# A change to a kernel

A Trainium2 kernel in Tile for eight cores. Each change is traced through the code before it is run; then its result is given, and at the end why.

## The inputs

From the reference program:

~~~python
kernel_name = 'mk_seq_preln_d1_jaxref_r8_f59ed2'
_drawn_inputs = setup_float32
def setup_float32(seed: int=0):
    np.random.seed(seed)
    _w = jnp.asarray
    def _L0_attn_setup():
        import jax, jax.numpy as jnp
        import numpy as np
        NUM_HEADS = 16
        def _stablemax3_s(x):
            pos = 1.0 + x * (1.0 + 0.5 * x * (1.0 + x / 3.0))
            neg = 1.0 / (1.0 - x * (1.0 - 0.5 * x * (1.0 - x / 3.0)))
            return jnp.where(x >= 0, pos, neg)
        def stablemax3(logits, axis=-1):
            logits = logits - jnp.max(logits, axis=axis, keepdims=True)
            s = _stablemax3_s(logits)
            return s / jnp.sum(s, axis=axis, keepdims=True)
        key = jax.random.key(0)
        k1, k2, k3 = jax.random.split(key, 3)
        B, S, D = (2, 256, 128)
        x = jax.random.normal(k1, (B, S, D), dtype=jnp.float32)
        w_qkv = jax.random.normal(k2, (3 * D, D), dtype=jnp.float32) * 0.02
        w_out = jax.random.normal(k3, (D, D), dtype=jnp.float32) * 0.02
        b_out = jnp.zeros((D,), dtype=jnp.float32)
        return {'x': x, 'w_qkv': w_qkv, 'w_out': w_out, 'b_out': b_out}
    _L0_attn_in = _L0_attn_setup()
    def _L0_ffn_setup():
        import jax, jax.numpy as jnp
        import numpy as np
        B, S, D, F, E, K = (4, 256, 128, 512, 4, 2)
        key = jax.random.key(0)
        k = jax.random.split(key, 6)
        x = jax.random.normal(k[0], (B, S, D), jnp.float32)
        router_w = jax.random.normal(k[1], (D, E), jnp.float32) * D ** (-0.5)
        router_b = jnp.zeros((E,), jnp.float32)
        w1 = jax.random.normal(k[2], (E, D, F), jnp.float32) * 0.02
        w3 = jax.random.normal(k[3], (E, D, F), jnp.float32) * 0.02
        w2 = jax.random.normal(k[4], (E, F, D), jnp.float32) * 0.02
        return {'x': x, 'router_w': router_w, 'router_b': router_b, 'w1': w1, 'w3': w3, 'w2': w2}
    _L0_ffn_in = _L0_ffn_setup()
    _d = {'L0_attn_x': _L0_attn_in['x'], 'L0_attn_w_qkv': _L0_attn_in['w_qkv'], 'L0_attn_w_out': _L0_attn_in['w_out'], 'L0_attn_b_out': _L0_attn_in['b_out'], 'L0_ffn_router_w': _L0_ffn_in['router_w'], 'L0_ffn_router_b': _L0_ffn_in['router_b'], 'L0_ffn_w1': _L0_ffn_in['w1'], 'L0_ffn_w3': _L0_ffn_in['w3'], 'L0_ffn_w2': _L0_ffn_in['w2']}
    _x0 = _d['L0_attn_x']
    _d['L0_attn_x'] = jax.random.normal(jax.random.fold_in(jax.random.key(0), 1), (32, 256, 128), dtype=_x0.dtype)
    del _x0
    return _d
def setup_float32(seed=0):
    import zlib
    import numpy as np
    out = dict(_drawn_inputs(seed))
    spreads = {'L0_attn_b_out': (0.0, 0.1), 'L0_ffn_router_b': (0.0, 0.8)}
    factors = {'L0_attn_w_qkv': 8.0,
     'L0_attn_w_out': 8.0,
     'L0_ffn_router_w': 8.0,
     'L0_ffn_w1': 6.373,
     'L0_ffn_w3': 6.343,
     'L0_ffn_w2': 6.352}
    for name, (base, spread) in spreads.items():
        noise = np.random.default_rng([zlib.crc32(name.encode()), seed]).standard_normal(out[name].shape)
        drawn = base * np.exp(spread * noise) if base else spread * noise
        out[name] = jnp.asarray(drawn.astype(out[name].dtype))
    for name, factor in factors.items():
        out[name] = (out[name] * factor).astype(out[name].dtype)
    return out
def setup_inputs():
    return {k: jnp.asarray(v).astype(jnp.bfloat16) for k, v in setup_float32(0).items()}
~~~

## The kernel

This version passes the check below. Lines that stand in the diff are not repeated here, as marked.

~~~python
# ... lines 1 to 3 stand in the diff
from concourse.masks import make_identity
# ... lines 5 to 25 stand in the diff
        pb = st.enter_context(tc.psum_pool(name="pbig", bufs=1))
        pm = st.enter_context(tc.psum_pool(name="pmisc", bufs=1))
        V, S, P, G = nc.vector, nc.scalar, nc.tensor, nc.gpsimd
        every = [cp.tile([128, 8, 256], BF, name=f"every{b}") for b in range(NB)]
        cc = st.enter_context(
# ... lines 31 to 275 stand in the diff
                cc.wait_inc(sems[b], inc, acquire=[every[b][:]])
# ... lines 277 to 288 stand in the diff
~~~

## The check

Each version is built for the chip and then run in the instruction-level simulator with its race detector on. The run must end, and the outputs must be finite and agree with the reference within bounds. A version can fail by a data race, a semaphore race, a deadlock, NaN or inf, wrong values, a read of memory that it has not written, or a refusal by the build. The simulator fills memory that was never written with NaN and refuses most reads of bytes that still belong to an earlier tile. Tile gives a tile its slot at its first write; tiles of one tag take their slots in the order in which the code first writes them, while other ready work may be reordered; a deadlock over slots is found when the kernel is built.

## Change 1, to the kernel above

~~~diff
--- before.py
+++ after.py
@@ -1,3 +1,4 @@
+from contextlib import ExitStack
 import concourse.bass as bass
 import concourse.tile as tile
 from concourse import mybir
@@ -5,21 +6,26 @@
 A = mybir.AluOpType
 F = mybir.ActivationFunctionType
 AX = mybir.AxisListType
+ET = mybir.EngineType
 BF = mybir.dt.bfloat16
+F16 = mybir.dt.float16
 F32 = mybir.dt.float32
+I32 = mybir.dt.int32
 EPS = 1e-5
 SCALE = 8.0 ** -0.5
 ROOT = 0.5960716379833215
 QC = 3.0 + 0.75 * ROOT * ROOT
+SH_HI = 1.595703125
+SH_LO = 1.0 + ROOT - SH_HI
 NB = 4
 GROUP = 2
+NT = GROUP * 256
 def input_shard_spec():
     return {"L0_attn_x": (("core_a", "core_b", "hbm"), None, None)}
 def kernel(tc, ins, outs):
     nc = tc.nc
     x_d = ins["L0_attn_x"]
     out_d = outs[0]
-    from contextlib import ExitStack
     with ExitStack() as st:
         cp = st.enter_context(tc.sbuf_pool(name="const", bufs=1))
         wp = st.enter_context(tc.sbuf_pool(name="work", bufs=2))
@@ -31,245 +37,318 @@
             tc.collective(replica_groups=[list(range(8))], shared_outs=[e[:] for e in every], sems=NB)
         )
         sems = cc.sems
+        xs = [cp.tile([128, 2, 128], BF, name=f"x{b}") for b in range(NB)]
+        wqkv = cp.tile([128, 3, 128], BF, name="wqkv")
+        wo = cp.tile([128, 128], BF, name="wo")
+        bo = cp.tile([1, 128], BF, name="bo")
+        rw = cp.tile([128, 4], BF, name="rw")
+        rb = cp.tile([1, 4], BF, name="rb")
+        w1 = cp.tile([128, 4, 512], BF, name="w1")
+        w3 = cp.tile([128, 4, 512], BF, name="w3")
+        w2 = cp.tile([128, 16, 128], BF, name="w2")
+        def loadx(b):
+            nc.sync.dma_start(out=xs[b][:], in_=x_d[b].rearrange("(p c) d -> p c d", c=2))
+        loadx(0)
+        nc.sync.dma_start(out=wqkv[:], in_=ins["L0_attn_w_qkv"].rearrange("(k r) d -> r k d", k=3))
+        for b in range(1, NB):
+            loadx(b)
+        nc.sync.dma_start(out=wo[:], in_=ins["L0_attn_w_out"][:, :])
+        nc.sync.dma_start(out=bo[:], in_=ins["L0_attn_b_out"][None, :])
+        nc.sync.dma_start(out=rw[:], in_=ins["L0_ffn_router_w"][:, :])
+        nc.sync.dma_start(out=rb[:], in_=ins["L0_ffn_router_b"][None, :])
+        nc.sync.dma_start(out=w1[:], in_=ins["L0_ffn_w1"].rearrange("e d f -> d e f"))
+        nc.sync.dma_start(out=w3[:], in_=ins["L0_ffn_w3"].rearrange("e d f -> d e f"))
+        nc.sync.dma_start(out=w2[:], in_=ins["L0_ffn_w2"].rearrange("e (c f) d -> f (e c) d", f=128))
+        st.enter_context(tc.manual_schedule(engines={ET.DVE, ET.Activation}))
         S.preload_act_table_set("natural_log_exp_and_others")
-        xs = []
-        for b in range(NB):
-            t = cp.tile([128, 2, 128], BF, name=f"x{b}")
-            nc.sync.dma_start(out=t[:], in_=x_d[b].rearrange("(p c) d -> p c d", c=2))
-            xs.append(t)
-        wqkv = cp.tile([128, 3, 128], BF, name="wqkv")
-        S.dma_start(out=wqkv[:], in_=ins["L0_attn_w_qkv"].rearrange("(k r) d -> r k d", k=3))
-        wo = cp.tile([128, 128], BF, name="wo")
-        S.dma_start(out=wo[:], in_=ins["L0_attn_w_out"][:, :])
-        bo = cp.tile([1, 128], BF, name="bo")
-        S.dma_start(out=bo[:], in_=ins["L0_attn_b_out"][None, :])
-        rw = cp.tile([128, 4], BF, name="rw")
-        S.dma_start(out=rw[:], in_=ins["L0_ffn_router_w"][:, :])
-        rb = cp.tile([1, 4], BF, name="rb")
-        S.dma_start(out=rb[:], in_=ins["L0_ffn_router_b"][None, :])
-        w1 = cp.tile([128, 4, 512], BF, name="w1")
-        nc.sync.dma_start(out=w1[:], in_=ins["L0_ffn_w1"].rearrange("e d f -> d e f"))
-        w3 = cp.tile([128, 4, 512], BF, name="w3")
-        nc.sync.dma_start(out=w3[:], in_=ins["L0_ffn_w3"].rearrange("e d f -> d e f"))
-        w2 = cp.tile([128, 16, 128], BF, name="w2")
-        nc.sync.dma_start(out=w2[:], in_=ins["L0_ffn_w2"].rearrange("e (c f) d -> f (e c) d", f=128))
         ident = cp.tile([128, 128], BF, name="ident")
         make_identity(nc, ident[:])
+        ident16 = cp.tile([128, 128], F16, name="ident16")
+        V.tensor_copy(ident16[:], ident[:])
         ones = cp.tile([1, 128], BF, name="ones")
         V.memset(ones[:], 1.0)
-        masks = cp.tile([128, 4], F32, name="masks")
-        V.tensor_reduce(out=masks[:], in_=ident[:].rearrange("p (g j e) -> p j g e", g=4, j=4), axis=AX.XY, op=A.add)
-        sel4 = cp.tile([128, 4], F32, name="sel4")
-        V.tensor_reduce(
-            out=sel4[:], in_=ident[:].rearrange("p (g u r j) -> p j g u r", g=4, u=4, r=2, j=4)[:, :, :, 0, :], axis=AX.XY, op=A.add
-        )
-        sel = cp.tile([128, 4, 128], BF, name="sel")
-        V.tensor_copy(sel[:], sel4[:].unsqueeze(2).to_broadcast([128, 4, 128]))
-        mms = [cp.tile([128, 2, 4, 32], BF, name=f"mm{i}") for i in range(2)]
-        for m in mms:
-            G.memset(m[:], 0.0)
-        vaugs = [cp.tile([128, 2, 16, 9], BF, name=f"vaug{i}") for i in range(2)]
-        for v in vaugs:
-            G.memset(v[:], 1.0)
-        tie = cp.tile([128, 4, 4], F32, name="tie")
-        V.memset(tie[:], 0.0)
-        for e in range(1, 4):
-            V.memset(tie[:, e, 0:e], 1.0)
         epst = cp.tile([128, 1], F32, name="epst")
         V.memset(epst[:], EPS)
         sqb = cp.tile([128, 1], F32, name="sqb")
         V.memset(sqb[:], -1.5 * ROOT)
-        qcb = cp.tile([128, 1], F32, name="qcb")
+        masks = cp.tile([128, 4], F32, name="masks")
+        sel6 = cp.tile([128, 4], F32, name="sel6")
+        selc = cp.tile([128, 4], F32, name="selc")
+        sel = cp.tile([128, 4, 128], F16, name="sel")
+        mms = [cp.tile([128, 2, 4, 32], F16, name=f"mm{i}") for i in range(2)]
+        for m in mms:
+            G.memset(m[:], 0.0)
+            G.memset(m[:, :, :, 4:6], 1.0)
+        vaugs = [cp.tile([128, 2, 16, 9], F16, name=f"vaug{i}") for i in range(NB)]
+        for v in vaugs:
+            G.memset(v[:], 1.0)
+        tie = cp.tile([128, GROUP * 2, 4, 4], F32, name="tie")
+        G.memset(tie[:], 0.0)
+        for e in range(1, 4):
+            G.memset(tie[:, :, e, 0:e], 1.0)
         wT = cp.tile([128, 4, 128], BF, name="wT")
-        wps = pm.tile([128, 4, 128], BF, name="wps", tag="misc", bufs=1)
-        for k in range(3):
-            P.transpose(wps[:, k, :], wqkv[:, k, :], ident[:])
-        P.transpose(wps[:, 3, :], wo[:], ident[:])
-        V.tensor_copy(wT[:], wps[:])
-        def layernorm(src_ps, dst, tagn):
-            mv = wp.tile([128, 2, 2], F32, name="mv", tag=tagn + "mv")
+        def misc(shape, dt, name):
+            return pm.tile(shape, dt, name=name, tag="misc", bufs=1)
+        def consts():
+            V.tensor_reduce(out=masks[:], in_=ident[:].rearrange("p (g j e) -> p j g e", g=4, j=4), axis=AX.XY, op=A.add)
+            V.tensor_scalar(out=masks[:], in0=masks[:], scalar1=-SCALE, scalar2=None, op0=A.mult)
+            iv = ident[:].rearrange("p (g r) -> p r g", g=4)
+            V.tensor_reduce(out=sel6[:], in_=iv[:, 0:4, :], axis=AX.X, op=A.add)
+            V.tensor_reduce(out=selc[:, 0:2], in_=iv[:, 4:6, :], axis=AX.X, op=A.add)
+            V.tensor_scalar(out=selc[:, 2:3], in0=selc[:, 0:1], scalar1=SH_HI, scalar2=None, op0=A.mult)
+            V.scalar_tensor_tensor(out=selc[:, 3:4], in0=selc[:, 1:2], scalar=SH_LO, in1=selc[:, 2:3], op0=A.mult, op1=A.add)
+            V.tensor_scalar(out=sel6[:], in0=sel6[:], scalar1=selc[:, 3:4], scalar2=None, op0=A.add)
+            V.tensor_copy(sel[:], sel6[:].unsqueeze(2).to_broadcast([128, 4, 128]))
+        def weights_T():
+            wps = misc([128, 4, 128], BF, "wps")
+            for k in range(3):
+                P.transpose(wps[:, k, :], wqkv[:, k, :], ident[:])
+            S.copy(wT[:, 0:3], wps[:, 0:3])
+        def wo_T():
+            wps = misc([128, 128], BF, "wps2")
+            P.transpose(wps[:], wo[:], ident[:])
+            S.copy(wT[:, 3], wps[:])
+        mvs1 = cp.tile([128, NB, 2, 2], F32, name="mvs1")
+        rs1 = cp.tile([128, NB, 2], F32, name="rs1")
+        def stats(src, mv):
+            st6 = wp.tile([128, 2, 6], F32, name="st6", bufs=3)
             for c in range(2):
-                st6 = wp.tile([128, 6], F32, name="st6", tag=tagn + "st6")
-                V.bn_stats(out=st6[:], in_=src_ps[:, c, :])
-                V.bn_aggr(out=mv[:, c, :], in_=st6[:])
-            rs = wp.tile([128, 2], F32, name="rs", tag=tagn + "rs")
-            S.activation(rs[:], mv[:, :, 1], F.Ln, bias=epst[:])
-            S.activation(rs[:], rs[:], F.Exp, scale=-0.5)
+                V.bn_stats(out=st6[:, c], in_=src[:, c, :])
             for c in range(2):
-                V.tensor_scalar(
-                    out=dst[:, c, :], in0=src_ps[:, c, :], scalar1=mv[:, c, 0:1], scalar2=rs[:, c : c + 1], op0=A.subtract, op1=A.mult
+                V.bn_aggr(out=mv[:, c, :], in_=st6[:, c])
+        def rstd_act(dst, var):
+            S.activation(dst, var, F.Ln, bias=epst[:])
+            S.activation(dst, dst, F.Exp, scale=-0.5)
+        def rstd_newton(dst, var, n):
+            ve = wp.tile([128, n], F32, name="ve", tag="nve")
+            h = wp.tile([128, n], F32, name="nh", tag="nh")
+            y2 = wp.tile([128, n], F32, name="ny2", tag="ny2")
+            V.tensor_scalar(out=ve[:], in0=var, scalar1=EPS, scalar2=None, op0=A.add)
+            V.tensor_scalar(out=h[:].bitcast(I32), in0=ve[:].bitcast(I32), scalar1=1, scalar2=None, op0=A.logical_shift_right)
+            V.tensor_scalar(out=dst.bitcast(I32), in0=h[:].bitcast(I32), scalar1=-1.0, scalar2=float(0x5F3759DF), op0=A.mult, op1=A.add)
+            for _ in range(3):
+                V.tensor_tensor(out=y2[:], in0=dst, in1=dst, op=A.mult)
+                V.scalar_tensor_tensor(out=y2[:], in0=y2[:], scalar=-0.5, in1=ve[:], op0=A.mult, op1=A.mult)
+                V.scalar_tensor_tensor(out=dst, in0=y2[:], scalar=1.5, in1=dst, op0=A.add, op1=A.mult)
+        def normalize(eng, src, dst, mv, rs):
+            for c in range(2):
+                eng.tensor_scalar(
+                    out=dst[:, c, :], in0=src[:, c, :], scalar1=mv[:, c, 0:1], scalar2=rs[:, c : c + 1], op0=A.subtract, op1=A.mult
                 )
-        def transpose2(src, dst, eng):
-            tp = pm.tile([128, 2, 128], BF, name="tp", tag="misc", bufs=1)
-            for c in range(2):
-                P.transpose(tp[:, c, :], src[:, c, :], ident[:])
-            if eng is S:
-                S.copy(dst[:], tp[:])
-            else:
-                V.tensor_copy(dst[:], tp[:])
-        qTs, kms = {}, {}
-        def pre(b):
-            xn = wp.tile([128, 2, 128], BF, name="xn")
-            layernorm(xs[b], xn, "l1")
-            xnT = wp.tile([128, 2, 128], BF, name="xnT")
-            transpose2(xn, xnT, V)
-            qk = pm.tile([128, 2, 256], F32, name="qk", tag="misc", bufs=1)
-            for k in range(2):
-                P.matmul(qk[:, k, :], lhsT=wT[:, k, :], rhs=xnT[:].rearrange("p c t -> p (c t)"), start=True, stop=True)
-            qT = wp.tile([128, 256], BF, name="qT")
-            S.copy(qT[:], qk[:, 0, :])
-            kT = wp.tile([128, 256], BF, name="kT")
-            S.mul(kT[:], qk[:, 1, :], -SCALE)
-            km = wp.tile([128, 4, 256], BF, name="km")
+        def transp(src_list, out_ps):
+            for i, s in enumerate(src_list):
+                P.transpose(out_ps[:, i, :], s, ident16[:])
+        qks, kms = {}, {}
+        def pre_stages(b, first):
+            d = {}
+            def s_norm():
+                d["xn"] = wp.tile([128, 2, 128], F16, name="xn")
+                normalize(V if first else G, xs[b], d["xn"], mvs1[:, b], rs1[:, b])
+            def s_T():
+                tp = misc([128, 2, 128], F16, "tp")
+                transp([d["xn"][:, c, :] for c in range(2)], tp)
+                d["xnT"] = wp.tile([128, 2, 128], F16, name="xnT")
+                (S.copy if first else V.tensor_copy)(d["xnT"][:], tp[:])
+            def s_qk():
+                qk = misc([128, 2, 256], F32, "qk")
+                for k in range(2):
+                    P.matmul(qk[:, k, :], lhsT=wT[:, k, :], rhs=d["xnT"][:].rearrange("p c t -> p (c t)"), start=True, stop=True)
+                qks[b] = cp.tile([128, 2, 256], F16, name=f"qk{b}")
+                S.copy(qks[b][:], qk[:])
+            def s_km():
+                kms[b] = cp.tile([128, 4, 256], F16, name=f"km{b}")
+                for j in range(4):
+                    (V if first and j % 2 == 0 else G).tensor_scalar(
+                        out=kms[b][:, j, :], in0=qks[b][:, 1, :], scalar1=masks[:, j : j + 1], scalar2=0.0, op0=A.mult, op1=A.add
+                    )
+            def s_v():
+                vps = misc([128, 2, 128], F32, "vps")
+                for c in range(2):
+                    P.matmul(vps[:, c, :], lhsT=d["xnT"][:, c, :], rhs=wT[:, 2, :], start=True, stop=True)
+                S.copy(vaugs[b][:, :, :, 0:8], vps[:].rearrange("p c (h e) -> p c h e", e=8))
+            return [s_norm, s_T, s_qk, s_km, s_v]
+        def a_half(n, sc):
+            b, g = divmod(n, 4)
+            r = slice(32 * g, 32 * g + 32)
+            a = pb.tile([128, 4, 256], F32, name="a", tag="a", bufs=1)
             for j in range(4):
-                G.tensor_scalar(out=km[:, j, :], in0=kT[:], scalar1=masks[:, j : j + 1], scalar2=0.0, op0=A.mult, op1=A.add)
-            vps = pm.tile([128, 2, 128], F32, name="vps", tag="misc", bufs=1)
-            for c in range(2):
-                P.matmul(vps[:, c, :], lhsT=xnT[:, c, :], rhs=wT[:, 2, :], start=True, stop=True)
-            va = vaugs[b % 2]
-            V.tensor_copy(va[:, :, :, 0:8], vps[:].rearrange("p c (h e) -> p c h e", e=8))
-            qTs[b], kms[b] = qT, km
-        mxs = {}
-        def amax(b):
-            qT, km = qTs[b], kms[b]
-            mx = wp.tile([128, 2, 4, 4], F32, name="mx")
-            for sc in range(2):
-                for g in range(4):
-                    r = slice(32 * g, 32 * g + 32)
-                    a = pb.tile([128, 4, 256], F32, name="a", tag="a", bufs=1)
-                    for j in range(4):
-                        P.matmul(a[:, j, :], lhsT=qT[r, sc * 128 : sc * 128 + 128], rhs=km[r, j, :], start=True, stop=True, tile_position=(32 * g, 0))
-                    V.tensor_reduce(out=mx[:, sc, g, :], in_=a[:], axis=AX.X, op=A.min, negate=True)
-            mm = mms[b % 2]
-            V.tensor_scalar(out=mm[:, :, :, 0:4], in0=mx[:], scalar1=1.0 + ROOT, scalar2=None, op0=A.add)
-            for sc in range(2):
-                V.scalar_tensor_tensor(
-                    out=mm[:, sc, :, 4:8], in0=mx[:, sc], scalar=1.0 + ROOT, in1=mm[:, sc, :, 0:4], op0=A.add, op1=A.subtract
-                )
-            mT = wp.tile([128, 256], BF, name="mT")
-            tp = pm.tile([128, 2, 128], BF, name="tp", tag="misc", bufs=1)
-            for c in range(2):
-                P.transpose(tp[:, c, :], mm[:, c].rearrange("p g r -> p (g r)"), ident[:])
-            V.tensor_copy(mT[:], tp[:].rearrange("p c t -> p (c t)"))
-            mxs[b] = mT
-        x2Ts, xgTs, oTs = {}, {}, {}
-        def attn(b):
-            qT, km, mT, va = qTs[b], kms[b], mxs[b], vaugs[b % 2]
-            pv = pm.tile([128, 2, 16, 9], F32, name="pv", tag="pv", bufs=1)
-            for g in range(4):
-                r = slice(32 * g, 32 * g + 32)
-                r8 = slice(32 * g, 32 * g + 8)
-                u = wp.tile([128, 2, 4, 256], BF, name="u")
-                for t in range(2):
-                    z = pb.tile([128, 4, 256], F32, name="z", tag="z", bufs=2)
-                    for j in range(4):
-                        P.matmul(z[:, j, :], lhsT=sel[r8, j, :], rhs=mT[r8, :], start=(j % 2 == 0), stop=False, tile_position=(32 * g, 0))
-                        P.matmul(z[:, j, :], lhsT=km[r, j, t * 128 : t * 128 + 128], rhs=qT[r, :], start=False, stop=(j % 2 == 1), tile_position=(32 * g, 0))
-                    w = wp.tile([128, 4, 256], BF, name="w", bufs=3)
-                    S.activation(w[:], z[:], F.Square, bias=sqb[:])
-                    V.scalar_tensor_tensor(
-                        out=u[:, t].rearrange("p j s -> p (j s)"), in0=w[:].rearrange("p j s -> p (j s)"), scalar=QC,
-                        in1=z[:].rearrange("p j s -> p (j s)"), op0=A.add, op1=A.mult,
-                    )
-                L = wp.tile([128, 2, 4, 256], F32, name="L")
-                S.activation(L[:], u[:], F.Ln)
-                p = wp.tile([128, 2, 4, 256], BF, name="p")
-                S.activation(p[:], L[:], F.Exp, scale=-1.0)
-                for j in range(4):
-                    h = 4 * g + j
-                    for sc in range(2):
-                        for t in range(2):
-                            first = g == 0 and j == 0 and sc == 0 and t == 0
-                            last = g == 3 and j == 3 and sc == 1 and t == 1
-                            P.matmul(pv[:, sc, h, :], lhsT=p[:, t, j, sc * 128 : sc * 128 + 128], rhs=va[:, t, h, :], start=first, stop=last)
-            rc = wp.tile([128, 2, 16], F32, name="rc")
-            V.reciprocal(rc[:], pv[:, :, :, 8])
-            o = wp.tile([128, 2, 128], BF, name="o")
-            V.tensor_tensor(
-                out=o[:].rearrange("p c (h e) -> p c h e", e=8), in0=pv[:, :, :, 0:8],
-                in1=rc[:].unsqueeze(3).to_broadcast([128, 2, 16, 8]), op=A.mult,
+                P.matmul(a[:, j, :], lhsT=qks[b][r, 0, sc * 128 : sc * 128 + 128], rhs=kms[b][r, j, :], start=True, stop=True, tile_position=(32 * g, 0))
+            V.tensor_reduce(out=mms[b % 2][:, sc, g, 0:4], in_=a[:], axis=AX.X, op=A.min, negate=True)
+        mTs = {}
+        def m_T(ns):
+            b = ns[0] // 4
+            gs = [n % 4 for n in ns]
+            tp = misc([128, 2, 128], F16, "mtp")
+            transp([mms[b % 2][:, c].rearrange("p g r -> p (g r)") for c in range(2)], tp)
+            mT = wp.tile([128, 2, 128], F16, name="mT", bufs=4)
+            lo, hi = 32 * gs[0], 32 * gs[-1] + 32
+            S.copy(mT[lo:hi], tp[lo:hi])
+            for n in ns:
+                mTs[n] = mT
+        ws, us, Ls, ps, zs, pvs = {}, {}, {}, {}, {}, {}
+        def z_sq(n, t):
+            b, g = divmod(n, 4)
+            r = slice(32 * g, 32 * g + 32)
+            r6 = slice(32 * g, 32 * g + 6)
+            z = pb.tile([128, 4, 256], F32, name="z", tag="z", bufs=2)
+            for j in range(4):
+                P.matmul(z[:, j, :], lhsT=sel[r6, j, :], rhs=mTs[n][r6].rearrange("p c s -> p (c s)"), start=(j % 2 == 0), stop=False, tile_position=(32 * g, 0))
+                P.matmul(z[:, j, :], lhsT=kms[b][r, j, t * 128 : t * 128 + 128], rhs=qks[b][r, 0, :], start=False, stop=(j % 2 == 1), tile_position=(32 * g, 0))
+            w = wp.tile([128, 4, 256], BF, name="w", bufs=3)
+            S.activation(w[:], z[:], F.Square, bias=sqb[:])
+            zs[t], ws[t] = z, w
+        def z_stt(n, t):
+            if t == 0:
+                us[n] = wp.tile([128, 2, 1024], F32, name="u")
+            V.scalar_tensor_tensor(
+                out=us[n][:, t], in0=ws[t][:].rearrange("p j s -> p (j s)"), scalar=QC,
+                in1=zs[t][:].rearrange("p j s -> p (j s)"), op0=A.add, op1=A.mult,
             )
-            oT = wp.tile([128, 2, 128], BF, name="oT", bufs=GROUP + 1)
-            transpose2(o, oT, S)
-            oTs[b] = oT
-            x2 = pm.tile([128, 2, 128], F32, name="x2", tag="misc", bufs=1)
-            resid(x2, b, True)
-            xn2 = wp.tile([128, 2, 128], BF, name="xn2")
-            layernorm(x2, xn2, "l2")
-            gb = b % GROUP
-            if gb == 0:
-                x2Ts[b // GROUP] = wp.tile([128, GROUP, 256], BF, name="x2T", bufs=2)
-                xgTs[b // GROUP] = wp.tile([128, 4, GROUP, 256], BF, name="xgT", bufs=2)
-            x2T, xgT = x2Ts[b // GROUP], xgTs[b // GROUP]
-            transpose2(xn2, x2T[:, gb].rearrange("p (c t) -> p c t", c=2), S)
-            lg = pm.tile([128, 2, 4], F32, name="lg", tag="misc", bufs=1)
-            for c in range(2):
-                P.matmul(lg[:, c, :], lhsT=x2T[:, gb, c * 128 : c * 128 + 128], rhs=rw[:], start=(c == 0), stop=False)
-                P.matmul(lg[:, c, :], lhsT=ones[:], rhs=rb[:], start=False, stop=(c == 1))
-            l = wp.tile([128, 2, 4], F32, name="l")
-            V.tensor_copy(l[:], lg[:])
-            m1 = wp.tile([128, 2], F32, name="m1")
-            V.tensor_reduce(out=m1[:], in_=l[:], axis=AX.X, op=A.max)
-            le = wp.tile([128, 2, 4], F32, name="le")
-            V.tensor_tensor(out=le[:], in0=l[:], in1=m1[:].unsqueeze(2).to_broadcast([128, 2, 4]), op=A.subtract)
-            S.activation(le[:], le[:], F.Exp)
-            dd = wp.tile([128, 2, 4, 4], F32, name="dd")
-            rk = wp.tile([128, 2, 4, 4], F32, name="rk")
-            for c in range(2):
-                V.tensor_tensor(
-                    out=dd[:, c], in0=l[:, c].unsqueeze(1).to_broadcast([128, 4, 4]),
-                    in1=l[:, c].unsqueeze(2).to_broadcast([128, 4, 4]), op=A.subtract,
-                )
-                V.scalar_tensor_tensor(out=rk[:, c], in0=dd[:, c], scalar=0.0, in1=tie[:], op0=A.is_equal, op1=A.mult)
-                V.scalar_tensor_tensor(out=rk[:, c], in0=dd[:, c], scalar=0.0, in1=rk[:, c], op0=A.is_gt, op1=A.add)
-            rank = wp.tile([128, 2, 4], F32, name="rank")
-            V.tensor_reduce(out=rank[:], in_=rk[:], axis=AX.X, op=A.add)
-            ge = wp.tile([128, 2, 4], F32, name="ge")
-            V.scalar_tensor_tensor(out=ge[:], in0=rank[:], scalar=1.5, in1=le[:], op0=A.is_lt, op1=A.mult)
-            gs = wp.tile([128, 2], F32, name="gs")
-            V.tensor_reduce(out=gs[:], in_=ge[:], axis=AX.X, op=A.add)
-            V.reciprocal(gs[:], gs[:])
-            gate = wp.tile([128, 2, 4], F32, name="gate")
-            V.tensor_tensor(out=gate[:], in0=ge[:], in1=gs[:].unsqueeze(2).to_broadcast([128, 2, 4]), op=A.mult)
-            xg = wp.tile([128, 2, 4, 128], BF, name="xg")
-            for c in range(2):
-                for e in range(4):
-                    G.tensor_scalar(out=xg[:, c, e, :], in0=xn2[:, c, :], scalar1=gate[:, c, e : e + 1], scalar2=0.0, op0=A.mult, op1=A.add)
-            gt = pm.tile([128, 4, 2, 128], BF, name="gt", tag="misc", bufs=1)
-            for e in range(4):
-                for c in range(2):
-                    P.transpose(gt[:, e, c, :], xg[:, c, e, :], ident[:])
-            V.tensor_copy(xgT[:, :, gb], gt[:].rearrange("p e c t -> p e (c t)"))
+        def ln(n):
+            L = wp.tile([128, 2, 1024], F32, name="L")
+            S.activation(L[:], us[n][:], F.Ln)
+            Ls[n] = L
+        def ex(n):
+            p = wp.tile([128, 2, 4, 256], F16, name="p")
+            S.activation(p[:].rearrange("p t j s -> p t (j s)"), Ls[n][:], F.Exp, scale=-1.0)
+            b, g = divmod(n, 4)
+            if g == 0:
+                pvs[b] = pm.tile([128, 2, 16, 9], F32, name="pv", tag="pv", bufs=1)
+            pv = pvs[b]
+            for j in range(4):
+                h = 4 * g + j
+                for sc in range(2):
+                    for t in range(2):
+                        first = g == 0 and j == 0 and sc == 0 and t == 0
+                        last = g == 3 and j == 3 and sc == 1 and t == 1
+                        P.matmul(pv[:, sc, h, :], lhsT=p[:, t, j, sc * 128 : sc * 128 + 128], rhs=vaugs[b][:, t, h, :], start=first, stop=last)
+        oTs, xn2s, x2Ts, xgTs, gates = {}, {}, {}, {}, {}
         def resid(ps, b, last):
             for c in range(2):
                 P.matmul(ps[:, c, :], lhsT=ident[:], rhs=xs[b][:, c, :], start=(c == 0), stop=False)
                 P.matmul(ps[:, c, :], lhsT=oTs[b][:, c, :], rhs=wT[:, 3, :], start=False, stop=False)
                 P.matmul(ps[:, c, :], lhsT=ones[:], rhs=bo[:], start=False, stop=(last and c == 1))
-        def ffn(q):
-            x2T, xgT = x2Ts[q], xgTs[q]
-            NT = GROUP * 256
-            hg = wp.tile([128, 16, NT], BF, name="hg", bufs=1)
-            for e in range(4):
-                for f2 in range(2):
-                    h1 = pb.tile([128, 2, NT], F32, name="h1", tag="a", bufs=1)
-                    h3 = pb.tile([128, 2, NT], F32, name="h3", tag="z", bufs=2)
-                    for i in range(2):
-                        fs = slice((f2 * 2 + i) * 128, (f2 * 2 + i) * 128 + 128)
-                        P.matmul(h1[:, i, :], lhsT=w1[:, e, fs], rhs=x2T[:].rearrange("p b t -> p (b t)"), start=True, stop=True)
-                    for i in range(2):
-                        fs = slice((f2 * 2 + i) * 128, (f2 * 2 + i) * 128 + 128)
-                        P.matmul(h3[:, i, :], lhsT=w3[:, e, fs], rhs=xgT[:, e].rearrange("p b t -> p (b t)"), start=True, stop=True)
-                    s1 = wp.tile([128, 2, NT], BF, name="s1", bufs=2)
-                    S.activation(s1[:], h1[:], F.Silu)
-                    k0 = e * 4 + f2 * 2
-                    V.tensor_tensor(out=hg[:, k0 : k0 + 2, :], in0=s1[:], in1=h3[:], op=A.mult)
+        def post_stages(b):
+            d = {}
+            q, gb = divmod(b, GROUP)
+            def s1():
+                d["rc"] = wp.tile([128, 2, 16], F32, name="rc")
+                V.reciprocal(d["rc"][:], pvs[b][:, :, :, 8])
+            def s2():
+                d["o"] = wp.tile([128, 2, 128], F16, name="o")
+                V.tensor_tensor(
+                    out=d["o"][:].rearrange("p c (h e) -> p c h e", e=8), in0=pvs[b][:, :, :, 0:8],
+                    in1=d["rc"][:].unsqueeze(3).to_broadcast([128, 2, 16, 8]), op=A.mult,
+                )
+            def s3():
+                tp = misc([128, 2, 128], F16, "tp")
+                transp([d["o"][:, c, :] for c in range(2)], tp)
+                oTs[b] = cp.tile([128, 2, 128], F16, name=f"oT{b}")
+                S.copy(oTs[b][:], tp[:])
+            def s4():
+                d["x2"] = misc([128, 2, 128], F32, "x2")
+                resid(d["x2"], b, True)
+                d["mv"] = wp.tile([128, 2, 2], F32, name="mv2")
+                stats(d["x2"], d["mv"])
+                d["rs"] = wp.tile([128, 2], F32, name="rs2")
+                rstd_newton(d["rs"][:], d["mv"][:, :, 1], 2)
+                xn2s[b] = cp.tile([128, 2, 128], F16, name=f"xn2{b}")
+                normalize(V, d["x2"], xn2s[b], d["mv"], d["rs"])
+            def s7():
+                if gb == 0:
+                    x2Ts[q] = cp.tile([128, GROUP, 256], F16, name=f"x2T{q}")
+                    xgTs[q] = cp.tile([128, 4, GROUP, 256], F16, name=f"xgT{q}")
+                tp = misc([128, 2, 128], F16, "tp")
+                transp([xn2s[b][:, c, :] for c in range(2)], tp)
+                S.copy(x2Ts[q][:, gb].rearrange("p (c t) -> p c t", c=2), tp[:])
+            return [s1, s2, s3, s4, s7]
+        def gate_stages(q):
+            T = GROUP * 2
+            d = {}
+            def g1():
+                lg = misc([128, T, 4], F32, "lg")
+                x2T = x2Ts[q][:].rearrange("p b t -> p (b t)")
+                for c in range(T):
+                    P.matmul(lg[:, c, :], lhsT=x2T[:, c * 128 : c * 128 + 128], rhs=rw[:], start=(c == 0), stop=False)
+                    P.matmul(lg[:, c, :], lhsT=ones[:], rhs=rb[:], start=False, stop=(c == T - 1))
+                d["l"] = wp.tile([128, T, 4], F32, name="l")
+                V.tensor_copy(d["l"][:], lg[:])
+            def g2():
+                l = d["l"]
+                dd = wp.tile([128, T, 4, 4], F32, name="dd")
+                for c in range(T):
+                    G.tensor_tensor(
+                        out=dd[:, c], in0=l[:, c].unsqueeze(1).to_broadcast([128, 4, 4]),
+                        in1=l[:, c].unsqueeze(2).to_broadcast([128, 4, 4]), op=A.subtract,
+                    )
+                d["dd"] = dd
+            def g3():
+                fl = "p a b c -> p (a b c)"
+                dd = d["dd"][:].rearrange(fl)
+                rk = wp.tile([128, T, 4, 4], F32, name="rk")
+                V.scalar_tensor_tensor(out=rk[:].rearrange(fl), in0=dd, scalar=0.0, in1=tie[:].rearrange(fl), op0=A.is_equal, op1=A.mult)
+                V.scalar_tensor_tensor(out=rk[:].rearrange(fl), in0=dd, scalar=0.0, in1=rk[:].rearrange(fl), op0=A.is_gt, op1=A.add)
+                rank = wp.tile([128, T, 4], F32, name="rank")
+                V.tensor_reduce(out=rank[:], in_=rk[:], axis=AX.X, op=A.add)
+                d["rank"] = rank
+            def g4():
+                ls = wp.tile([128, T, 4], F32, name="ls")
+                V.scalar_tensor_tensor(out=ls[:], in0=d["rank"][:], scalar=1.5, in1=d["l"][:], op0=A.is_lt, op1=A.mult)
+                sm = wp.tile([128, T], F32, name="sm")
+                V.tensor_reduce(out=sm[:], in_=ls[:], axis=AX.X, op=A.add)
+                th = wp.tile([128, T, 4], F32, name="th")
+                V.scalar_tensor_tensor(out=th[:], in0=sm[:].unsqueeze(2).to_broadcast([128, T, 4]), scalar=-0.5, in1=d["l"][:], op0=A.mult, op1=A.add)
+                S.activation(th[:], th[:], F.Tanh)
+                d["th"] = th
+            def g5():
+                hs = wp.tile([128, T, 4], F32, name="hs")
+                V.tensor_scalar(out=hs[:], in0=d["rank"][:], scalar1=1.5, scalar2=0.5, op0=A.is_lt, op1=A.mult)
+                gt = wp.tile([128, T, 4], F32, name="gate")
+                V.scalar_tensor_tensor(out=gt[:], in0=d["th"][:], scalar=1.0, in1=hs[:], op0=A.add, op1=A.mult)
+                gates[q] = gt
+            def xg(gb):
+                b = q * GROUP + gb
+                def f():
+                    x = wp.tile([128, 2, 4, 128], F16, name="xg")
+                    for e in range(4):
+                        for c in range(2):
+                            (G if c == 0 else V).tensor_scalar(
+                                out=x[:, c, e, :], in0=xn2s[b][:, c, :], scalar1=gates[q][:, gb * 2 + c, e : e + 1], scalar2=0.0, op0=A.mult, op1=A.add
+                            )
+                    d[gb] = x
+                def t():
+                    ps = misc([128, 4, 2, 128], F16, "xgp")
+                    for e in range(4):
+                        for c in range(2):
+                            P.transpose(ps[:, e, c, :], d[gb][:, c, e, :], ident16[:])
+                    S.copy(xgTs[q][:, :, gb], ps[:].rearrange("p e c t -> p e (c t)"))
+                return [f, t]
+            return [g1, g2, g3, g4, g5] + xg(0) + xg(1)
+        hgs = {}
+        def ffn_chunk(q, i):
+            e, f2 = divmod(i, 2)
+            if i == 0:
+                hgs[q] = cp.tile([128, 16, NT], BF, name=f"hg{q}")
+            h1 = pb.tile([128, 2, NT], F32, name="h1", tag="a", bufs=1)
+            h3 = pb.tile([128, 2, NT], F32, name="h3", tag="z", bufs=2)
+            for k in range(2):
+                fs = slice((f2 * 2 + k) * 128, (f2 * 2 + k) * 128 + 128)
+                P.matmul(h1[:, k, :], lhsT=w1[:, e, fs], rhs=x2Ts[q][:].rearrange("p b t -> p (b t)"), start=True, stop=True)
+            for k in range(2):
+                fs = slice((f2 * 2 + k) * 128, (f2 * 2 + k) * 128 + 128)
+                P.matmul(h3[:, k, :], lhsT=w3[:, e, fs], rhs=xgTs[q][:, e].rearrange("p b t -> p (b t)"), start=True, stop=True)
+            s1 = wp.tile([128, 2, NT], BF, name="s1", bufs=2)
+            S.activation(s1[:], h1[:], F.Silu)
+            k0 = e * 4 + f2 * 2
+            V.tensor_tensor(out=hgs[q][:, k0 : k0 + 2, :], in0=s1[:], in1=h3[:], op=A.mult)
+        def finish(q):
             for gb in range(GROUP):
                 b = q * GROUP + gb
-                y = pm.tile([128, 2, 128], F32, name="y", tag="misc", bufs=1)
+                y = pm.tile([128, 2, 128], F32, name="y", tag="pv", bufs=1) if gb else misc([128, 2, 128], F32, "y")
                 resid(y, b, False)
                 for c in range(2):
                     for k in range(16):
-                        P.matmul(y[:, c, :], lhsT=hg[:, k, gb * 256 + c * 128 : gb * 256 + c * 128 + 128], rhs=w2[:, k, :], start=False, stop=(c == 1 and k == 15))
+                        P.matmul(y[:, c, :], lhsT=hgs[q][:, k, gb * 256 + c * 128 : gb * 256 + c * 128 + 128], rhs=w2[:, k, :], start=False, stop=(c == 1 and k == 15))
                 ob = wp.tile([128, 256], BF, name="ob")
                 S.copy(ob[:], y[:].rearrange("p c d -> p (c d)"))
                 inc = cc.remote_dma_broadcast_einops(every[b][:], ob[:], remote_sem=sems[b], repeat="R p f -> S p R f")
@@ -277,12 +356,86 @@
                 nc.sync.dma_start(
                     out=out_d.rearrange("(r b) (p c) d -> b p r (c d)", b=NB, c=2)[b], in_=every[b][:]
                 )
-        pre(0)
-        amax(0)
-        for b in range(NB):
-            if b + 1 < NB:
-                pre(b + 1)
-                amax(b + 1)
-            attn(b)
-            if b % GROUP == GROUP - 1:
-                ffn(b // GROUP)
+        from collections import deque
+        queue = deque()
+        def slot(n=1):
+            for _ in range(n):
+                if queue:
+                    queue.popleft()()
+        stats(xs[0], mvs1[:, 0])
+        rstd_act(rs1[:, 0], mvs1[:, 0, :, 1])
+        weights_T()
+        p0 = pre_stages(0, True)
+        p0[0]()
+        p0[1]()
+        consts()
+        for f in p0[2:4]:
+            f()
+        a_half(0, 0)
+        a_half(0, 1)
+        m_T([0])
+        a_half(1, 0)
+        a_half(1, 1)
+        m_T([1])
+        queue.append(p0[4])
+        def ln1_rest():
+            for b in range(1, NB):
+                stats(xs[b], mvs1[:, b])
+            rstd_act(rs1[:, 1:NB], mvs1[:, 1:NB, :, 1])
+        queue.append(ln1_rest)
+        queue.extend(pre_stages(1, False))
+        queue.append(wo_T)
+        halves = [(n, sc) for n in range(2, 16) for sc in range(2)]
+        hi = 0
+        per_step = {0: 3, 1: 3}
+        pairs_done = {}
+        for k in range(16):
+            b, g = divmod(k, 4)
+            reds = halves[hi : hi + per_step.get(k, 2)]
+            hi += len(reds)
+            def red():
+                if reds:
+                    n, sc = reds.pop(0)
+                    a_half(n, sc)
+                    if sc == 1 and n % 2 == 1:
+                        queue.appendleft(lambda n=n: m_T([n - 1, n]))
+            z_sq(k, 0)
+            ns = 1
+            red()
+            ns = 2 if k == 0 else 1
+            slot(ns)
+            if k > 0:
+                ln(k - 1)
+            z_stt(k, 0)
+            slot(ns)
+            z_sq(k, 1)
+            red()
+            while reds:
+                red()
+            slot(ns)
+            if k > 0:
+                ex(k - 1)
+                if g == 0:
+                    queue.extend(post_stages(b - 1))
+                    if (b - 1) % GROUP == GROUP - 1:
+                        queue.extend(gate_stages((b - 1) // GROUP))
+                if g == 1 and b + 2 < NB:
+                    queue.extend(pre_stages(b + 2, False))
+            z_stt(k, 1)
+            slot(ns)
+        while queue:
+            slot()
+        ln(15)
+        ex(15)
+        tail = deque(post_stages(3) + gate_stages(1))
+        for i in range(8):
+            ffn_chunk(0, i)
+            for _ in range(2 if i > 0 else 1):
+                if tail:
+                    tail.popleft()()
+        while tail:
+            tail.popleft()()
+        finish(0)
+        for i in range(8):
+            ffn_chunk(1, i)
+        finish(1)
~~~

### Trace

1. The diff in order.
   - Header: adds `ET`, `F16`, `I32`, `SH_HI`, `SH_LO`, `NT`.
   - Loads: every input goes on `nc.sync`, and then `manual_schedule` fixes DVE and Activation order.
   - Constants: `ident16`, `masks`, `sel6`, `selc`, F16 `sel`, `mms` with columns 4:6 at 1.0, four `vaugs`, and `tie` widened to four chunks.
   - Layer norm: split into `stats`, `rstd_act`, `rstd_newton` and `normalize`.
   - Attention: `pre_stages`, `a_half`, `m_T`, `z_sq`, `z_stt`, `ln`, `ex`, on PSUM tags `misc`, `a`, `z`, `pv`.
   - After attention: `post_stages`, `gate_stages`, `ffn_chunk`, and `finish` with the second `y` on tag `pv`.
   - Driver: a deque of stages popped by `slot`, then a tail. The semaphore lines in `finish` stay.

2. PSUM space. `a`/`h1` is 4 KiB at one buffer, which is 2 banks. `z`/`h3` is 4 KiB at two, which is 4 banks. `misc` is at most 2048 bytes (`qk` is 2·256·4, `xgp` is 4·2·128·2), 1 bank. `pv` is 1152 bytes and `y` 1024, 1 bank. That makes 8, exactly what exists. In SBUF the largest constants are `hg` 2×16 KiB, `every` 16 KiB, and `km` and `xgT` 8 KiB each, for under 100 KiB; work is led by `u` and `L` at 16 KiB each and comes to about 65 KiB. The sum is well clear of 208 KiB.

3. Does every `mTs[k]`, `kms[b]` and `qks[b]` exist when the Python reads it? Start: queue = `s_v(0)`, `ln1_rest`, five stages of b=1, `wo_T`.
   - k=0 takes halves (2,0),(2,1),(3,0) and pops two stages at each of four slots: all eight, ending with `wo_T`.
   - k=1 takes (3,1), which puts `m_T([2,3])` at the left; the next slot pops it. (4,0),(4,1) use `kms[1]`, made at k=0. `pre_stages(2)` is appended and `s_norm` popped.
   - k=2 pops `s_T`, `s_qk`, `m_T([4,5])`, `s_km`; k=3 pops `s_v`. `a_half(8,0)` comes at k=5, after `kms[2]`.
   - k=4 makes `m_T([6,7])`, appends `post_stages(0)` and pops `s1`. k=5 pops `s2`, `s3`, `s4`, `s7`.
   - k=6 pops norm, transpose, `m_T([8,9])`, `s_qk` for b=3; k=7 pops `s_km`, `s_v`. `a_half(12,0)` comes at k=9.
   - k=8 makes `m_T([10,11])`, k=10 `m_T([12,13])`, k=12 `m_T([14,15])`, each ahead of its first `z_sq`.

   All names are there in time.

4. Can fixed DVE/ACT order deadlock on slots? A cycle needs a tile read in code after a later tile has claimed its slot. Every `misc` tile is written and drained inside one function, and so is every `a`. For `z`, `z_stt(k,0)` precedes `z_sq(k,1)`, and `z_stt(k,1)` precedes the next trip, so two buffers hold. `ln(k-1)` reads `u` before `z_stt(k,0)` takes another. The fifth `mT` arrives at k=4 and replaces the tile used at k=0; the seventh at k=8 replaces the one used at k=3.

5. The tightest one is `pv`, with one buffer. `ex(4)` at k=5 first writes the new tile; `s1` ran at k=4 and `s2` in k=5's first slot, both before `ex(4)`. At k=8 and k=9 the same holds. Before k=12, gate stages remain: k=10 pops `g1`, `g2`, `m_T`, `g3`; k=11 pops `g4`, `g5`, then the first `xg` pair; k=12 pops the second pair, then `m_T`, then `s1(2)`. `s2(2)` opens k=13 ahead of `ex(12)`. The tail runs `s1`, `s2` of b=3 before `y` takes `pv`. No cycle appears.

6. Tail count: `post_stages(3)` has 5 and `gate_stages(1)` has 9, so 14. The chunks offer 1+7·2 = 15, so `xgTs[1]` and `x2Ts[1]` are complete before `ffn_chunk(1,0)`. `xgTs[0]` was finished at k=12.

7. Is the shift in `z` still present? Column r of `iv` sums the identity over quadrants, so `sel6[p,j]` is 1 where p%32==j; `selc` marks rows 4 and 5. `selc[:,3]` holds `SH_HI` at row 4 and `SH_LO` at row 5, added to all four columns. `mms` columns 4:6 are 1.0, so rows 4 and 5 of each `mT` quadrant are ones and K=6 covers them. 1.595703125 is 1634/1024, exact in F16. Thus z = max + 1.59607 − logit, as before. F16 rounding of the maximum costs about 2^-11 relative. `z` stays near 1.596 or above, so `Ln` sees positive input.

8. Are unwritten bytes read? `m_T` copies only `lo:hi`, but `r6` of group g lies in that range. The transposes read whole `mms` tiles, filled by the memset. Both `selc[:,2:3]` and `[:,3:4]` are written before use. `wps` slot 3 is no longer written and only 0:3 is copied; `wT[:,3]` comes from `wo_T` at k=0, and its first reader is `s4` at k=5.

9. PSUM accumulation. In `z`, two j share a bank, with `start` only at even j. The PSUM page of the Trainium skill says a matmul without `first_mm` overwrites where the bit is clear, so odd j begins clean. `pv` starts once for its bank; `lg` starts at c=0 and its other columns are disjoint. In `a`, each j is one complete matmul, so a second clear loses nothing.

10. Newton root: can the integer step be wrong on an FP32 ALU? The VectorE page of the Trainium skill says integers are exact only below 2^24. `h` is near 5e8, so the seed is off by about a hundred units in the last place, tiny next to the seed's own few percent. The shift alone is a raw-bit op. Three iterations compute y(1.5 − 0.5·ve·y²), which converge.

11. Gate: `dd` is l_j − l_e, ties count j<e, and rank below 1.5 keeps two. `th` = tanh(l − half the kept sum), and 0.5(1+th) is the two-way softmax. That is equal algebra.

12. Operand legality. GpSimd touches only SBUF: `xs`, `qks`, `l`, `xn2s`. Transposes match F16 in, out and identity, or BF with `ident`. Some matmuls mix BF with F16 (`wT` with `xnT`, `w1` with `x2T`); the Trainium skill does not say that two 16-bit formats may not mix. `tensor_reduce` to F16 uses min, which selects and does not sum.

13. Range of F16 `p`: it equals 1/(6·cubic); logit gaps near 25 give roughly 5e-5, at the edge of subnormal, with negligible weight.

14. Weighing: the riskiest new access is the single `pv` slot under fixed engine order, closed by `s2` being popped before `ex(4b)`. Residual risk lies in the 16-bit mixing and the F16 reduce. The forecast is a pass.

Verdict before the run: it passes the check (chance of passing: 77 in 100).

### Result

The version passed the check.

## Why change 1 passed

A near version deadlocked:

~~~text
concourse.bass_interp.DeadlockException: Deadlock detected!
Tile h1_1489 (needed by I-1491, InstMatmult from kernel.py::338) is waiting for a slot of tag 'a' of pool 'pbig' (bufs=1); all of that tag's slots are held by h1_1478.
Tile x2_1340 (needed by I-1341, InstMatmult from kernel.py::228) is waiting for a slot of tag 'pv' of pool 'pmisc' (bufs=1); all of that tag's slots are held by pv_1306.
Tile z_1412 (needed by I-1413, InstMatmult from kernel.py::195) is waiting for a slot of tag 'z' (without tag= or offset=, a tile's tag is its name) of pool 'pbig' (bufs=2); all of that tag's slots are held by z_1329, z_1373.
[cut]
~~~

From that version to this one:

~~~diff
--- before.py
+++ after.py
@@ -247,12 +247,10 @@
                 S.copy(oTs[b][:], tp[:])
             def s4():
-                d["x2"] = pm.tile([128, 2, 128], F32, name="x2", tag="pv", bufs=1)
+                d["x2"] = misc([128, 2, 128], F32, "x2")
                 resid(d["x2"], b, True)
                 d["mv"] = wp.tile([128, 2, 2], F32, name="mv2")
                 stats(d["x2"], d["mv"])
-            def s5():
                 d["rs"] = wp.tile([128, 2], F32, name="rs2")
                 rstd_newton(d["rs"][:], d["mv"][:, :, 1], 2)
-            def s6():
                 xn2s[b] = cp.tile([128, 2, 128], F16, name=f"xn2{b}")
                 normalize(V, d["x2"], xn2s[b], d["mv"], d["rs"])
@@ -264,5 +262,5 @@
                 transp([xn2s[b][:, c, :] for c in range(2)], tp)
                 S.copy(x2Ts[q][:, gb].rearrange("p (c t) -> p c t", c=2), tp[:])
-            return [s1, s2, s3, s4, s5, s6, s7]
+            return [s1, s2, s3, s4, s7]
         def gate_stages(q):
             T = GROUP * 2
@@ -403,4 +401,5 @@
                         queue.appendleft(lambda n=n: m_T([n - 1, n]))
             z_sq(k, 0)
+            ns = 1
             red()
             ns = 2 if k == 0 else 1
~~~

The tight spot is tag `pv`: one slot shared by each batch's accumulator. The rule is stated under "The check": tiles of one tag are first written in code order. With `manual_schedule` fixing Vector and Scalar order, a tile must not wait for a holder whose last reader stands on those engines behind work that needs the waiting tile.

The line that keeps this right is `d["x2"] = misc([128, 2, 128], F32, "x2")`, with statistics, Newton step and `normalize` in the same `s4`. `x2` is claimed and drained in one stage, off `pv`. The `pv` reads in `s2` come before the next batch's `ex`: for batch 2, at k=13's first slot, with `ex(12)` after the third.

The near version put `x2` on `pv` and used seven stages. Counting pops, xg's last stage, `s1` and `s2` take k=13's first three slots, `ex(12)` claims `pv` for batch 3, and `s4` of batch 2 comes at k=14. `x2` then waits for an accumulator released only after `ex(15)`, while its `stats` sit on Vector ahead of `z_stt(14, 0)`. The message fits: `x2_1340` waits on `pv_1306`; `z_1412` waits on `z_1329` and `z_1373`, likely the two z tiles of k=14. The `h1` wait is likely downstream. The added `ns = 1` is inert, since `ns` is reassigned.

On a chip. No chip run of this version is shown, and a pass in the simulator leaves that open.

The trace in hindsight. The forecast was right. Step 5 decided it, together with the pop counts of step 3 and the one-function drain of `misc` in step 4. Recounted, k=12 pops the second xg pair, `m_T([14, 15])` and `s1` of batch 2, and k=13 opens with `s2`, so the order holds. The tail count of 5+9=14 stages against 15 places also holds. The pass settles the open doubts of steps 12 and 14, for the builder and simulator only: BF with F16 matmul operands and the F16 minimum reduce are accepted. Step 12 rested there on the Trainium skill not saying; no left-out line was needed.

To carry over. When stages popped from a queue share a one-slot PSUM tag under a fixed engine order, count the pops to the last batch and check that each tile of the tag is drained before the next one's first write in code order. Changing the number of stages moves those positions.
